# A change to a kernel

A Trainium2 kernel in raw Bass. Each change is traced through the code before it is run; then its result is given, and at the end why.

## The inputs

The reference program's inputs, by name, type and shape:

~~~text
x: float32 [4096, 128]
adj: float32 [4096, 4096]
L0_gnn_context: float32 [4096, 256]
L0_gnn_W_common: float32 [128, 256]
L0_gnn_w_left: float32 [128]
L0_gnn_b_left: float32 []
L0_gnn_w_right: float32 [128]
L0_gnn_b_right: float32 []
L0_ffn_Wr: float32 [128, 8]
L0_ffn_br: float32 [8]
L0_ffn_ln_g: float32 [8, 128]
L0_ffn_ln_b: float32 [8, 128]
L0_ffn_W1: float32 [8, 128, 512]
L0_ffn_b1: float32 [8, 512]
L0_ffn_W2: float32 [8, 512, 128]
L0_ffn_b2: float32 [8, 128]
~~~

## The kernel

This version passes the check below. Parts that the changes do not touch are left out, as marked.

~~~python
import concourse.bass as bass
from concourse import mybir
from contextlib import ExitStack
FP32 = mybir.dt.float32
FP32R = mybir.dt.float32r
U32 = mybir.dt.uint32
ALU = mybir.AluOpType
BF16 = mybir.dt.bfloat16
I32 = mybir.dt.int32
U8 = mybir.dt.uint8
ACT = mybir.ActivationFunctionType
AX_X = mybir.AxisListType.X
P = 128
N = 4096
D = 128
T = N // P
KC = 256 // P
IT = 4
G = T // IT
GI = IT * P
JC = 512
C = N // JC
JB = JC // P
RING = 4
NB = N // P
E = 8
H = 512
HB = H // P
DA = D + 1
SLOPE = 0.2
EPS = 1e-5
CT = 4
PAIRS = 4
XT = 8
DEEP = 4
AHEAD = 4
EARLY_TESTS = 1
TEST_AHEAD = 3
W1_GROUP = 3
PW = D + 2
TR = 2 * P
REGION = N + TR
NT = 2 * N // TR + E - 1
EARLY = 16
UNROLL = 8
LAST = (NT - 1) // UNROLL
XS = 4
PADS = E * REGION
SPARE = NT - 2 * N // TR
class Count:
    def __init__(self, engine, sem):
        self.engine, self.sem, self.base, self.n = engine, sem, 0, 0
    def __call__(self, instruction):
        instruction.then_inc(self.sem, 1)
        self.n += 1
        self.wait()
    def mark(self, instruction):
        instruction.then_inc(self.sem, 1)
        self.n += 1
    def wait(self, but=0):
        self.engine.wait_ge(self.sem, self.base + self.n - but)
    def enter(self, i, per_step):
        self.outside, self.per_step = self.base + self.n, per_step
        self.base, self.n = self.outside + i * per_step, 0
    def leave(self, steps):
        assert self.n == self.per_step, (self.n, self.per_step)
        self.base, self.n = self.outside + steps * self.per_step, 0
def build(nc, x, adj, context, W_common, w_left, b_left, w_right, b_right,
          Wr, br, ln_g, ln_b, W1, b1, W2, b2, out):
    ctx = ExitStack()
    with ctx:
        def sb(name, shape, dt=FP32):
            return ctx.enter_context(nc.sbuf_tensor(name, shape, dt))
        def sem(name):
            return ctx.enter_context(nc.semaphore(name))
        routed_rows = nc.dram_tensor("routed_rows", (PADS + SPARE * TR, PW), FP32, kind="Internal").ap()
        results = nc.dram_tensor("results", (2 * N + (E + SPARE) * TR, D), FP32, kind="Internal").ap()
# ... lines 78 to 95 left out
        before = sb("before", [P, P], BF16)
        wc_sb = sb("w_common", [P, KC * P])
        wlr = sb("w_left_right", [P, 2])
        wck = sb("w_folded", [P, KC, 2])
        wrows = sb("w_folded_rows", [P, 2, KC * P])
# ... lines 101 to 109 left out
        half = sb("minus_half", [P, T])
        quarter_d, inverse_d, eps = (sb(n, [P, XT]) for n in ("quarter_d", "inverse_d", "eps"))
        wr_sb = sb("w_router", [P, E])
        br_row = sb("br_row", [P, E])
# ... lines 114 to 149 left out
        with ExitStack() as graph_layer:
            ring = graph_layer.enter_context(nc.sbuf_tensor("adj_ring", [P, RING, IT, JC], FP32))
        w1e = sb("w1_of_tile", [P, 2, 2, H], FP32R)
        hT = sb("hidden_T", [P, 2, HB, TR])
        xs = sb("tile_rows", [P, XS, 2, PW])
        yb = sb("y_biased", [P, 2, 2, D])
        xT_hi = sb("tile_T_high", [P, 2, TR], FP32R)
        xT_lo = sb("tile_T_low", [P, 2, TR], FP32R)
        sb("rest_of_ring", [P, RING * IT * JC - 2 * 2 * H - 2 * HB * TR - XS * 2 * PW - 2 * 2 * TR - 2 * 2 * D])
        res = ring[:].rearrange("p a b c -> p (a b c)").rearrange("p (k t d) -> p k t d", k=2, t=T)
        ps = ctx.enter_context(nc.psum_tensor("psum", [P, 8, 512], FP32))
        SUMS, TURN, Y_T, BETA = 0, 2, 6, 7
        MAXES = TURN + 1
        psH, psX, psY = 0, 4, (5, 7)
        ld_small, ld_x, ld_w1, ld_w2 = sem("ld_small"), [sem(f"ld_x{k}") for k in range(T // XT)], sem("ld_w1"), sem("ld_w2")
        ld_ctx = [sem(f"ld_ctx{k}") for k in range(T // CT)]
        ld_bias, ld_biases, ld_ln_rows = sem("ld_bias"), sem("ld_left_right_bias"), sem("ld_ln_rows")
        ln_cols_ps, ln_cols_ok, lefts = sem("ln_cols_ps"), sem("ln_cols_ok"), sem("lefts_done")
        adj_ld = [sem(f"adj_loaded{k}") for k in range(RING)]
        consts, rows_sb, dots = sem("consts_ready"), sem("folded_rows_sb"), sem("dots")
        dve_own, act_own, pool_own, pool_held = sem("dve_own"), sem("act_own"), sem("pool_own"), sem("pool_held")
        folded, folded_sb = sem("folded"), sem("folded_sb")
        ctxT_ps, ctxT_sb, ctxT_used = sem("ctxT_ps"), sem("ctxT_sb"), sem("ctxT_used")
        rowmax, maxes_ps, allmax, v_ready, beta_in, beta_ok = (
            sem(n) for n in ("rowmax", "row_maxima_everywhere", "allmax", "v_ready", "beta_in", "beta_row_ok"))
        brow_ps = sem("brow_ps")
        var_ready, rstd_ready = sem("var_ready"), sem("rstd_ready")
        tested_first, tested, turned, masked, p_free = (
            sem(n) for n in ("first_adj_tested", "adj_tested", "adj_turned", "masked", "p_free"))
        sums_free, first_sums = sem("sums_free"), sem("first_sums_done")
        y_ready, yT_ps, yT_sb, lg_ps, lg_in, lg_exp = (sem(n) for n in ("y_ready", "yT_ps", "yT_sb", "lg_ps", "lg_in", "lg_exp"))
        rden_ok, relu_ok, x_new, stats_ok, norm_ok = (sem(n) for n in ("rden_ok", "relu_ok", "x_new", "stats_ok", "norm_ok"))
        xn_ready, pay_ready, either_ok, rank_ps, slot_ok, scattered = (sem(n) for n in ("xn_ready", "pay_ready", "either_ok", "rank_ps", "slot_ok", "scattered"))
        lnb_ps, bias_ready, table_ok, pads_out = sem("lnb_ps"), sem("bias_ready"), sem("table_ok"), sem("pads_out")
        xs_ld = [sem(f"rows_loaded{k}") for k in range(XS)]
        x_turned, xT_sb = sem("x_turned"), sem("xT_sb")
        w1_high, w1_split, x_low = sem("w1_high"), sem("w1_split"), sem("x_low")
        w1_there, last_var, last_bias = sem("w1_there"), sem("last_var"), sem("last_bias")
# ... lines 188 to 198 left out
        def wait_tested(engine, n):
            if n < EARLY_TESTS:
                engine.wait_ge(tested_first, n + 1)
            else:
                engine.wait_ge(tested, n - EARLY_TESTS + 1)
        def by_group(rows):
            return rows.rearrange("p (g i) d -> p g (i d)", i=IT)
        def steps(engine, body, before):
            for k in range(EARLY):
                for serve in before.get(k, ()):
                    serve()
                body(k // UNROLL, k % UNROLL)
            for serve in before.get(EARLY, ()):
                serve()
            with engine.Fori(EARLY // UNROLL, LAST) as h:
                for q in range(UNROLL):
                    body(h, q)
            for q in range(NT - UNROLL * LAST):
                body(LAST, q)
        def shifted(h, q, d):
            return h + (q + d) // UNROLL, (q + d) % UNROLL
        def exists(h, q):
            return not (isinstance(h, int) and not 0 <= UNROLL * h + q < NT)
        block = ctx.enter_context(nc.Block())
        @block.sync
        def _(sp):
            def load(n):
                sp.dma_start(ring[:, n % RING], adj_v[n // C, n % C]).then_inc(adj_ld[n % RING], 16)
            def context_in(k):
                at = slice(CT * k, CT * (k + 1))
                sp.dma_start(by_group(ctx_sb[:, at]), context_v[:, k * CT // IT:(k + 1) * CT // IT]).then_inc(ld_ctx[k], 16)
            def x_in(k):
                at = slice(XT * k, XT * (k + 1))
                sp.dma_start(by_group(xt[:, at]), x_v[:, k * XT // IT:(k + 1) * XT // IT]).then_inc(ld_x[k], 16)
            for k in range(4):
                context_in(k)
# ... lines 235 to 259 left out
            def pads(e0, e1):
                sp.wait_ge(pads_known, 1)
                for e in range(e0, e1):
                    at = sp.value_load(pad_at[0:1, e:e + 1], min_val=e * REGION, max_val=e * REGION + N)
                    sp.dma_start(routed_rows[bass.ds(at, TR)].rearrange("(a p) w -> p a w", p=P), padt[:, 2 * e:2 * e + 2]).then_inc(pads_out, 16)
            def all_rows_out():
                sp.wait_ge(pads_out, 16 * E)
                sp.wait_ge(table_ok, 2)
                sp.wait_ge(scattered, 16 * 2 * T)
# ... lines 269 to 271 left out
            def rows_in(h, q):
                if not (isinstance(h, int) and UNROLL * h + q < XS):
                    sp.wait_ge(row_info, UNROLL * h + (q + 1 - XS))
                at = sp.value_load(table[0:1, 1, bass.ds(UNROLL * h + q, 1)], min_val=0, max_val=PADS + (SPARE - 1) * TR)
                sp.dma_start(xs[:, q % XS], routed_rows[bass.ds(at, TR)].rearrange("(a p) w -> p a w", p=P)).then_inc(xs_ld[q % XS], 16)
# ... lines 277 to 289 left out
        def _(pool):
# ... lines 291 to 297 left out
            nc.gpsimd.affine_select(out=ident[:], in_=ones[:], compare_op=ALU.is_equal, fill=0.0, base=0,
                                    pattern=[[-1, P]], channel_multiplier=1).then_inc(consts, 2)
            nc.gpsimd.memset(half[:], -0.5).then_inc(consts, 1)
            nc.gpsimd.affine_select(out=before[:], in_=onesb[:], compare_op=ALU.is_gt, fill=0.0, base=0,
                                    pattern=[[1, P]], channel_multiplier=-1).then_inc(consts, 1)
            for t, pattern, base, mult in ((iota8[:], [[1, E]], 0, 0), (region0[:], [[REGION, E]], 0, 0), (carry[:], [[REGION, E]], 0, 0),
                                           (kk[:], [[1, NT]], 0, 0)):
                nc.gpsimd.iota(t, pattern=pattern, base=base, channel_multiplier=mult,
                               allow_small_or_imprecise_dtypes=True).then_inc(consts, 1)
            nc.gpsimd.iota(dest[:], pattern=[[1, T], [N, 2]], base=0, channel_multiplier=T,
                           allow_small_or_imprecise_dtypes=True).then_inc(consts, 1)
            nc.gpsimd.iota(padt[:, :, D], pattern=[[P, 2 * E]], base=2 * N + TR * E, channel_multiplier=1,
                           allow_small_or_imprecise_dtypes=True).then_inc(spares_set, 1)
            def moments(v, m, n, ready, k, times=None):
                own.mark(nc.gpsimd.tensor_tensor(m[0], v[1], v[4], ALU.add))
# ... lines 313 to 327 left out
            def x_moments(k):
                pool.wait_ge(x_stats, k + 1)
                at = slice(XT * k, XT * (k + 1))
                moments([stats[:, at, n] for n in range(6)], [ms[:, n, at] for n in range(8)], XT, x_norm_ok, 2 * k - 2,
                        xh[:, at, D])
            pool.wait_ge(consts, 3)
            pool.wait_ge(var_ready, 1)
            nc.gpsimd.tensor_tensor(ms[:, 5, 0:XT], ms[:, 4, 0:XT], half[:, 0:XT], ALU.pow).then_inc(rstd_ready, 1)
            pool.wait_ge(v_ready, 2)
            x_moments(1)
            def carry_wait(done):
                pool.wait_ge(pool_held, done + 1)
                nc.gpsimd.tensor_tensor(held[:, 0:1], held[:, 0:1], held[:, 0:1], ALU.mult).then_inc(pool_held, 1)
            nc.gpsimd.memset(held[:, 0:1], 0.0).then_inc(pool_held, 1)
            def post_moments(g, k):
                pool.wait_ge(stats_ok, 2 * g + (k + 1))
                moments([post_stats[:, k, :, n] for n in range(6)], [pm[:, k, n] for n in range(8)], IT, norm_ok, 4 * g + 2 * k)
            def scatter(g, i):
                for k in range(2):
                    pool.indirect_dma_start(out=routed_rows, out_offset=bass.IndirectOffsetOnAxis(ap=slot[:, i, k:k + 1], axis=0),
                                            in_=pay[:, i, k], in_offset=None).then_inc(scattered, 16)
            def add_to_x(g):
                pool.wait_ge(relu_ok, g + 1)
                nc.gpsimd.tensor_tensor(xt[:, bass.ds(IT * g, IT)], xt[:, bass.ds(IT * g, IT)], y1[:], ALU.add).then_inc(x_new, 1)
            def destinations(g, done=None):
                own(nc.gpsimd.tensor_copy(pay[:, :, :, D], dest[:, bass.ds(IT * g, IT)]))
                pool.wait_ge(xn_ready, g + 1)
                pool.wait_ge(slot_ok, g + 1)
                carry_wait(g if done is None else done)
            def post(g):
# ... lines 358 to 361 left out
                if g == 2:
                    pool.wait_ge(spares_out, 16)
                    nc.gpsimd.iota(padt[:, :, D], pattern=[[P, 2 * E]], base=2 * N, channel_multiplier=1,
                                   allow_small_or_imprecise_dtypes=True).then_inc(consts, 1)
                if g:
                    scatter(g - 1, 2)
# ... lines 368 to 378 left out
            def low_w1(e):
                at = slice(e * H, (e + 1) * H)
                pool.wait_ge(w1_high, e + 1)
                nc.gpsimd.tensor_tensor(w1[:, at], w1[:, at], w1_hi[:, at], ALU.subtract).then_inc(w1_split, 1)
            def last_power(k):
                pool.wait_ge(last_var, k + 1)
                nc.gpsimd.tensor_tensor(pm[:, k, 6], pm[:, k, 3], half[:, 0:IT], ALU.pow).then_inc(norm_ok, 2)
# ... lines 386 to 390 left out
            pool.dma_start(ln_rows[2 * E:2 * E + E * HB], b1.rearrange("e (j p) -> (e j) p", p=P)).then_inc(ld_ln_rows, 16)
            pool.dma_start(br_row[:], br.rearrange("(a e) -> a e", a=1).broadcast_to([P, E])).then_inc(ld_bias, 16)
            pool.dma_start(b2_row[:], b2.rearrange("(a e) d -> a (e d)", a=1).broadcast_to([P, E * D])).then_inc(ld_bias, 16)
            for g in range(G - 1):
                post(g)
# ... lines 396 to 400 left out
            ROWS_AT = 5
            def second_power():
                pool.wait_ge(scattered, 16 * 2 * IT * (G - 1))
                last_power(1)
            def last_rows():
                destinations(G - 1, G - 1 + ROWS_AT)
                scatter(G - 1, 0)
                scatter(G - 1, 1)
            def last_rows_too():
                scatter(G - 1, 2)
                scatter(G - 1, 3)
            def send(h, q):
                pool.wait_ge(y_gated, UNROLL * h + (q + 1))
                carry_wait(UNROLL * h + (q + G - (1 if isinstance(h, int) and UNROLL * h + q < ROWS_AT else 0)))
                for a in range(2):
                    pool.indirect_dma_start(out=results, out_offset=bass.IndirectOffsetOnAxis(ap=dq[:, q, a:a + 1], axis=0),
                                            in_=yo[:, q, a], in_offset=None).then_inc(sent[q], 16)
            steps(pool, send, {2: (second_power,), ROWS_AT: (last_rows,), ROWS_AT + 1: (last_rows_too,)})
        @block.scalar
        def _(act):
            own = Count(act, act_own)
            def test(n):
                act.wait_ge(adj_ld[n % RING], 16 * (n // RING + 1))
                if n >= RING:
                    act.wait_ge(turned, n - RING + 1)
                for k in range(2):
                    at = slice(k * IT // 2, (k + 1) * IT // 2)
                    last = nc.scalar.activation(mring[:, n % RING, at], ring[:, n % RING, at], ACT.Sign)
                last.then_inc(tested, 1)
            act.dma_start(wc_sb[:], W_common).then_inc(ld_small, 16)
            for col, w in ((1, w_right), (0, w_left)):
                act.dma_start(wlr[:, col:col + 1], w.rearrange("(h o) -> h o", o=1)).then_inc(ld_small, 16)
            for col, b in ((0, b_left), (1, b_right)):
                act.dma_start(blr[:, col:col + 1], b.rearrange("(a o) -> a o", a=1).broadcast_to([P, 1])).then_inc(ld_biases, 16)
            act.wait_ge(folded, 2)
            nc.scalar.activation(wrows[:].rearrange("p o k -> p (o k)"), ps[:, 4], ACT.Copy).then_inc(rows_sb, 1)
            for n in range(PAIRS):
                act.wait_ge(ctxT_ps, n + 1)
                if n >= 2:
                    act.wait_ge(ctxT_used, n - 1)
                nc.scalar.activation(ctxT[:, n % 2], ps[:, 5 + n % 2], ACT.Copy).then_inc(ctxT_sb, 1)
            act.wait_ge(allmax, 1)
            nc.scalar.activation(xh[:, :, D], lr[:, 1], ACT.Exp, bias=rmax[:, 3:4], scale=SLOPE).then_inc(v_ready, 1)
            nc.scalar.activation(wv[:], lr[:, 1], ACT.Exp, bias=rmax[:, 2:3], scale=1.0 - SLOPE).then_inc(v_ready, 1)
            def beta_exp(g):
                act.wait_ge(brow_ps, g + 1)
                if g >= 2:
                    act.wait_ge(masked, (g - 1) * NB)
                nc.scalar.activation(beta_row[:, g % 2], ps[:, BETA], ACT.Exp, scale=SLOPE - 1.0).then_inc(beta_ok, 1)
            def save_sums(g):
                for k, (s, n) in enumerate(((first_sums, g + 1), (p_free, (g + 1) * NB))):
                    act.wait_ge(s, n)
                    nc.scalar.activation(gsum[:, 2 * k:2 * k + 2].rearrange("p b d -> p (b d)"),
                                         ps[:, SUMS + k, 0:2 * DA], ACT.Copy).then_inc(sums_free, 1)
            def post_relu(g):
                act.wait_ge(rden_ok, g + 1)
                for i in range(IT):
                    last = nc.scalar.activation(y1[:, i], gsum[:, i, 0:D], ACT.Relu, scale=rden[:, i:i + 1])
                last.then_inc(relu_ok, 1)
            def post_norm(g, last=False):
                if last:
                    act.wait_ge(last_bias, 1)
                else:
                    act.wait_ge(norm_ok, 4 * g + 2)
                for i in range(IT):
                    last = nc.scalar.activation(y1[:, i], xt[:, bass.ds(IT * g + i, 1)].rearrange("p a d -> p (a d)"), ACT.Identity,
                                                scale=pm[:, 0, 6, i:i + 1], bias=pm[:, 0, 7, i:i + 1])
                last.then_inc(y_ready, 1)
            def post_T(g):
                act.wait_ge(yT_ps, g + 1)
                nc.scalar.activation(yT[:], ps[:, Y_T], ACT.Copy).then_inc(yT_sb, 1)
            def post_tokens(g, last=False):
                if last:
                    act.wait_ge(last_bias, 2)
                else:
                    act.wait_ge(norm_ok, 4 * g + 4)
                for i in range(IT):
                    last = nc.scalar.activation(pay[:, i, 0, 0:D], y1[:, i], ACT.Identity,
                                                scale=pm[:, 1, 6, i:i + 1], bias=pm[:, 1, 7, i:i + 1])
                own(last)
                nc.scalar.activation(pay[:, :, 1, 0:D], pay[:, :, 0, 0:D], ACT.Copy).then_inc(xn_ready, 1)
            def post_exp(g):
                act.wait_ge(lg_in, g + 1)
                nc.scalar.activation(lg[:], lgs[:], ACT.Exp).then_inc(lg_exp, 1)
            def normal_x(k):
                act.wait_ge(x_norm_ok, 2 * k)
                for t in range(XT * k, XT * (k + 1)):
                    nc.scalar.activation(xh[:, t, 0:D], xt[:, t], ACT.Identity, scale=ms[:, 6, t:t + 1], bias=ms[:, 7, t:t + 1]).then_inc(xh_ok, 1)
            def scale_w1(e):
                act.wait_ge(lnb_ps, e + 1)
                at = slice(e * H, (e + 1) * H)
                nc.scalar.activation(w1[:, at], w1[:, at], ACT.Copy, scale=gcol[:, e:e + 1]).then_inc(w1_scaled, 1)
            def high_w1(e):
                act.wait_ge(w1_scaled, e + 1)
                at = slice(e * H, (e + 1) * H)
                nc.scalar.activation(w1_hi[:, at].bitcast(FP32R), w1[:, at], ACT.Copy).then_inc(w1_high, 1)
            services = {0: (save_sums,), 1: (post_relu,), 3: (post_norm,), 4: (post_T,), 5: (post_exp,), 6: (post_tokens,)}
            def ln_columns():
                act.wait_ge(ln_cols_ps, 1)
                nc.scalar.activation(ln_cols[:], ps[:, BETA, 0:2 * E + E * HB], ACT.Copy).then_inc(ln_cols_ok, 1)
            def first_group():
                for n in (1, 2):
# ... lines 503 to 513 left out
            def group(g):
                for c in range(C):
                    if g * C + c + TEST_AHEAD < G * C:
                        test(g * C + c + TEST_AHEAD)
                    for serve in services.get(c, ()):
                        serve(g - 1)
                    if g == 2 and c == 1:
                        ln_columns()
                    if c == 3 and g < G - 1:
                        beta_exp(g + 1)
                    if c >= 6 and 0 <= 2 * (g - W1_GROUP) + c - 6 < E:
                        scale_w1(2 * (g - W1_GROUP) + c - 6)
                        high_w1(2 * (g - W1_GROUP) + c - 6)
# ... lines 527 to 531 left out
            def turn_out(h, q):
                if not (isinstance(h, int) and UNROLL * h + q < 2):
                    act.wait_ge(h_ps, UNROLL * h + (q - 1))
                act.wait_ge(x_turned, UNROLL * h + (q + 1))
                nc.scalar.activation(xT_hi[:, q % 2], ps[:, psX, 0:TR], ACT.Copy).then_inc(xT_sb, 1)
            def gelu(h, q):
                e = act.value_load(table[0:1, 0, bass.ds(UNROLL * h + q, 1)], min_val=0, max_val=E - 1)
                if not (isinstance(h, int) and UNROLL * h + q < 2):
                    act.wait_ge(y_ps, UNROLL * h + (q - 1))
                act.wait_ge(h_ps, UNROLL * h + (q + 1))
                for j in range(HB):
                    last = nc.scalar.activation(hT[:, q % 2, j], ps[:, psH + 2 * (q % 2) + j // 2, (j % 2) * TR:(j % 2 + 1) * TR],
                                                ACT.Gelu, bias=b1c[:, bass.ds(e * HB + j, 1)])
                last.then_inc(h_gelu, 1)
            def gate(h, q):
                act.wait_ge(y_added, UNROLL * h + (q + 1))
                for a in range(2):
                    last = nc.scalar.activation(yo[:, q, a], yb[:, q % 2, a], ACT.Copy, scale=gq[:, q, a:a + 1])
                last.then_inc(y_gated, 1)
            act.wait_ge(bias_ready, E // 2)
# ... lines 552 to 555 left out
            def step(h, q):
                gelu(h, q)
                if exists(h, q + 2):
                    turn_out(*shifted(h, q, 2))
                if exists(h, q - 1):
                    gate(*shifted(h, q, -1))
            between = {2: (lambda: post_norm(G - 1, last=True),),
                       3: (lambda: post_T(G - 1),),
                      5: (lambda: post_exp(G - 1),),
                      6: (lambda: post_tokens(G - 1, last=True),),
                      EARLY: (lambda: act.wait_ge(table_ok, 2),)}
            steps(act, step, between)
            gate((NT - 1) // UNROLL, (NT - 1) % UNROLL)
        @block.vector
        def _(dve):
            own = Count(dve, dve_own)
            def centre(a, n):
                v = [stats[:, a:a + n, k] for k in range(6)]
                m = [ms[:, k, a:a + n] for k in range(6)]
                own.mark(nc.vector.tensor_tensor(m[0], v[1], v[4], ALU.add))
                own.mark(nc.vector.tensor_tensor(m[1], v[1], v[4], ALU.subtract))
                own(nc.vector.tensor_tensor(m[2], v[2], v[5], ALU.add))
                own.mark(nc.vector.tensor_scalar(m[3], m[0], 0.5, None, ALU.mult))
                own(nc.vector.tensor_tensor(m[5], m[1], m[1], ALU.mult))
                own(nc.vector.scalar_tensor_tensor(m[0], m[5], D / 4.0, m[2], ALU.mult, ALU.add))
                nc.vector.tensor_scalar(m[4], m[0], 1.0 / D, EPS, ALU.mult, ALU.add).then_inc(var_ready, 1)
            dve.wait_ge(folded, 1)
            nc.vector.tensor_copy(wck[:].rearrange("p k o -> p (k o)"), ps[:, 1, 0:2 * KC]).then_inc(folded_sb, 1)
            def stats_of(t):
                dve.wait_ge(ld_x[t // XT], 16)
                for t in range(t, t + XT // 2):
                    own.mark(nc.vector.bn_stats(stats[:, t], xt[:, t]))
                if (t + 1) % XT == 0:
                    own.wait()
                    nc.vector.memset(hold[:], 0.0).then_inc(x_stats, 1)
            def first_normal():
                dve.wait_ge(rstd_ready, 1)
                dve.wait_ge(v_ready, 1)
                own(nc.vector.tensor_tensor(ms[:, 6, 0:XT], ms[:, 5, 0:XT], xh[:, 0:XT, D], ALU.mult))
            def normal(t):
                nc.vector.tensor_scalar(xh[:, t, 0:D], xt[:, t], ms[:, 3, t:t + 1], ms[:, 6, t:t + 1],
                                        ALU.subtract, ALU.mult).then_inc(xh_first, 1)
            def test(n):
                dve.wait_ge(adj_ld[n % RING], 16 * (n // RING + 1))
                for k in range(2):
                    at = slice(k * IT // 2, (k + 1) * IT // 2)
                    ins = nc.vector.tensor_scalar(mring[:, n % RING, at], ring[:, n % RING, at], 0.0, None, ALU.is_gt)
                ins.then_inc(tested_first, 1)
            def dot(t, o):
                own.mark(nc.vector.scalar_tensor_tensor(junk[:, t % 2], ctx_sb[:, t], 1.0, wrows[:, o], ALU.mult, ALU.mult,
                                                        accum_out=lr[:, o, t:t + 1]))
                own.wait(1)
            def left_of(t):
                dot(t, 0)
                if t % XT == XT - 1:
                    at = slice(t + 1 - XT, t + 1)
                    own.wait()
                    nc.vector.tensor_scalar(lR[:, at], lr[:, 0, at], rmax[:, 4:5], 0.0, ALU.add, ALU.max).then_inc(lefts, 1)
            dve.wait_ge(rows_sb, 1)
            for t in range(2 * PAIRS, T):
                if t == 20:
                    stats_of(0)
                    stats_of(XT // 2)
                    centre(0, XT)
                if t % CT == 0:
                    dve.wait_ge(ld_ctx[t // CT], 16)
                dot(t, 1)
            dve.wait_ge(ctxT_used, PAIRS)
            own.mark(nc.vector.tensor_copy(lr[:, 1, 0:2 * PAIRS],
                                           ps[:, 0, 0:4 * PAIRS].rearrange("p (t o) -> p o t", o=2)[:, 1]))
            dve.wait_ge(ld_biases, 2 * 16)
            own.mark(nc.vector.tensor_tensor(rmax[:, 5:6], blr[:, 0:1], blr[:, 1:2], ALU.add))
# ... lines 628 to 639 left out
            def post_sums(g):
                dve.wait_ge(sums_free, 2 * g + 2)
                nc.vector.reciprocal(rden[:], gsum[:, :, D]).then_inc(rden_ok, 1)
            def post_stats_of(g, k, i):
                if i == 0:
                    dve.wait_ge(y_ready if k else x_new, g + 1)
                    nc.vector.memset(hold[:], 0.0)
                for n in (i, i + 1):
                    ins = nc.vector.bn_stats(post_stats[:, k, n], y1[:, n] if k else xt[:, IT * g + n])
                    own.mark(ins)
                if i == 2:
                    own.wait()
                    nc.vector.memset(hold[:], 0.0).then_inc(stats_ok, 1)
            def post_logits(g):
                dve.wait_ge(lg_ps, g + 1)
                own.mark(nc.vector.tensor_tensor(lg[:], ps[:, Y_T, 0:IT * E].rearrange("p (i e) -> p i e", i=IT),
                                                 br_row[:].unsqueeze(1).broadcast_to([P, IT, E]), ALU.add))
            def post_logits_max(g):
                own.wait()
                own(nc.vector.tensor_reduce(rtop[:], lg[:], AX_X, ALU.max))
                nc.vector.tensor_tensor(lgs[:], lg[:], rtop[:].unsqueeze(2).broadcast_to([P, IT, E]), ALU.subtract).then_inc(lg_in, 1)
            def post_top(g):
                dve.wait_ge(lg_exp, g + 1)
                nc.vector.memset(hold[:], 0.0)
                for i in range(IT):
                    own.mark(nc.vector.max(top[:, i], lg[:, i]))
            def post_which(g):
                own.wait()
                nc.vector.memset(hold[:], 0.0)
                for i in range(IT):
                    own.mark(nc.vector.max_index(topi[:, i], top[:, i], lg[:, i]))
                own.mark(nc.vector.tensor_tensor(rtop[:], top[:, :, 0], top[:, :, 1], ALU.add))
            def post_chosen(g):
                dve.wait_ge(norm_ok, 4 * g + 3)
                own.wait()
                own.mark(nc.vector.reciprocal(rtop[:], rtop[:]))
                own(nc.vector.tensor_tensor(chosen[:], iota8[:].unsqueeze(1).unsqueeze(1).broadcast_to([P, IT, 2, E]),
                                            topi[:, :, 0:2].unsqueeze(3).broadcast_to([P, IT, 2, E]), ALU.is_equal))
                nc.vector.tensor_tensor(either[:], chosen[:, :, 0], chosen[:, :, 1], ALU.add).then_inc(either_ok, 1)
                own.mark(nc.vector.tensor_tensor(pay[:, :, :, D + 1], top[:, :, 0:2],
                                                 rtop[:].unsqueeze(2).broadcast_to([P, IT, 2]), ALU.mult))
            def post_slots(g):
                dve.wait_ge(rank_ps, g + 1)
                own(nc.vector.tensor_tensor(place[:], ps[:, Y_T, 64:64 + IT * E].rearrange("p (i e) -> p i e", i=IT),
                                            carry[:].unsqueeze(1).broadcast_to([P, IT, E]), ALU.add))
                own.mark(nc.vector.tensor_tensor(carry[:], carry[:], ps[:, Y_T, 64 + IT * E:64 + IT * E + E], ALU.add))
                own.mark(nc.vector.tensor_tensor(picked[:], chosen[:], place[:].unsqueeze(2).broadcast_to([P, IT, 2, E]), ALU.mult))
            def post_slots_out(g):
                own.wait()
                own(nc.vector.tensor_reduce(slotf[:], picked[:], AX_X, ALU.add))
                nc.vector.tensor_copy(slot[:], slotf[:]).then_inc(slot_ok, 1)
            def fold_b1(e):
                dve.wait_ge(lnb_ps, e + 2)
                at = slice(e * HB, (e + 2) * HB)
                nc.vector.tensor_tensor(b1c[:, at], b1c[:, at], ps[:, BETA, at], ALU.add).then_inc(bias_ready, 1)
            def post_x(g):
                dve.wait_ge(relu_ok, g + 1)
                rows = slice(IT * g, IT * (g + 1))
                nc.vector.tensor_tensor(xt[:, rows], xt[:, rows], y1[:], ALU.add).then_inc(x_new, 1)
            def post_moments(g, k):
                post_stats_of(g, k, 0)
                post_stats_of(g, k, 2)
                v = [post_stats[:, k, :, n] for n in range(6)]
                m = [pm[:, k, n] for n in range(8)]
                own.mark(nc.vector.tensor_tensor(m[0], v[1], v[4], ALU.add))
                own.mark(nc.vector.tensor_tensor(m[1], v[1], v[4], ALU.subtract))
                own(nc.vector.tensor_tensor(m[2], v[2], v[5], ALU.add))
                own.mark(nc.vector.tensor_scalar(m[5], m[0], -0.5, None, ALU.mult))
                own(nc.vector.tensor_tensor(m[3], m[1], m[1], ALU.mult))
                own(nc.vector.scalar_tensor_tensor(m[4], m[3], D / 4.0, m[2], ALU.mult, ALU.add))
                nc.vector.tensor_scalar(m[3], m[4], 1.0 / D, EPS, ALU.mult, ALU.add).then_inc(last_var, 1)
            def post_bias(g, k):
                m = [pm[:, k, n] for n in range(8)]
                dve.wait_ge(norm_ok, 4 * g + (2 * k + 2))
                nc.vector.tensor_tensor(m[7], m[5], m[6], ALU.mult).then_inc(last_bias, 1)
            def count_tiles(over):
                own(nc.vector.tensor_tensor(ntile[:, 0], carry[:], region0[:], ALU.subtract))
                own(nc.vector.tensor_scalar(ntile_i[:, 0], ntile[:, 0], float(over), None, ALU.add))
                own(nc.vector.tensor_scalar(ntile_i[:, 1], ntile_i[:, 0], TR.bit_length() - 1, None, ALU.logical_shift_right))
                own(nc.vector.tensor_copy(ntile[:, 1], ntile_i[:, 1]))
            def first_sums_of_tiles():
                own.mark(nc.vector.tensor_scalar(ntile[:, 2], ntile[:, 1], -float(TR), float(REGION), ALU.mult, ALU.add))
                own(nc.vector.tensor_copy(ntile[:, 3, 0:1], ntile[:, 1, 0:1]))
                sum_tiles(1, E // 2)
            def sum_tiles(e0, e1):
                for e in range(e0, e1):
                    own(nc.vector.tensor_tensor(ntile[:, 3, e:e + 1], ntile[:, 3, e - 1:e], ntile[:, 1, e:e + 1], ALU.add))
            def compare_tiles(n):
                shape = [P, E, n]
                own(nc.vector.tensor_tensor(cmp[:, 0, :, 0:n], kk[:, 0:n].unsqueeze(1).broadcast_to(shape),
                                            ntile[:, 3].unsqueeze(2).broadcast_to(shape), ALU.is_ge))
                own(nc.vector.tensor_tensor(cmp[:, 1, :, 0:n], cmp[:, 0, :, 0:n], ntile[:, 2].unsqueeze(2).broadcast_to(shape), ALU.mult))
                for k in range(2):
                    own.mark(nc.vector.tensor_reduce(tab[:, k, 0:n], cmp[:, k, :, 0:n].rearrange("p e n -> p n e"), AX_X, ALU.add))
            def fill_table(k0, n):
                own.wait()
                own.mark(nc.vector.scalar_tensor_tensor(tab[:, 2, 0:n], kk[:, 0:n], float(TR), tab[:, 1, 0:n], ALU.mult, ALU.add))
                own(nc.vector.tensor_scalar(table[:, 0, k0:k0 + n], tab[:, 0, 0:n], float(E - 1), None, ALU.min))
            def take_early():
                own(nc.vector.tensor_tensor(taken[:, 1, 0:E], ntile[:, 3], ntile[:, 1], ALU.subtract))
                own(nc.vector.tensor_scalar(taken[:, 2, 0:E], taken[:, 1, 0:E], -1.0, float(EARLY), ALU.mult, ALU.add))
                own.mark(nc.vector.memset(taken[:, 0, E:E + 1], 0.0))
                own(nc.vector.scalar_tensor_tensor(taken[:, 0, 0:E], taken[:, 2, 0:E], 0.0, ntile[:, 1], ALU.max, ALU.min))
            def fill_early():
                fill_table(0, EARLY)
                nc.vector.tensor_copy(table[:, 1, 0:EARLY], tab[:, 2, 0:EARLY]).then_inc(table_ok, 1)
# ... lines 746 to 752 left out
            LN_STATS = {0: 8, 1: 12, 6: 16, 7: 20, 12: 24, 13: 28}
            def turned_mask(b):
                return ps[:, TURN + b // JB % RING].bitcast(U8).rearrange("p (i k) -> p k i", k=JB)[:, b % JB]
            LEFT_AT = (1, 5, 7, 9, 14, 16, 17, 21)
            def group(g):
                for b in range(NB):
                    B = g * NB + b
                    if g == 0:
                        if b < XT:
                            normal(b)
                        if b in LN_STATS:
                            stats_of(LN_STATS[b])
                    elif b in services:
                        services[b](g - 1)
                    if g < 3 and (b >= 16 if g == 0 else b in LEFT_AT):
                        if g == 0 and b % 2 == 0:
                            left_of(XT + (b - 16) // 2)
                        if g:
                            left_of(XT * (g + 1) + LEFT_AT.index(b))
                    if g == G - 1 and b in early_table:
                        early_table[b]()
                    if b == 28 and 0 <= g - W1_GROUP < E // 2:
                        fold_b1(2 * (g - W1_GROUP))
                    if b % JB == 0:
                        dve.wait_ge(turned, B // JB + 1)
                    if b == 0:
                        dve.wait_ge(beta_ok, g + 1)
                    if B >= DEEP:
                        dve.wait_ge(p_free, B + 1 - DEEP)
                    nc.vector.scalar_tensor_tensor(pbuf[:, b % DEEP], beta_row[:, g % 2], wv[:, b:b + 1],
                                                   turned_mask(b), ALU.max, ALU.mult).then_inc(masked, 1)
            dve.wait_ge(v_ready, 2)
            for g in range(G):
                if g == 1:
                    dve.wait_ge(ld_bias, 3 * 16)
                    dve.wait_ge(consts, 9)
                group(g)
            post_sums(G - 1)
            def count_last():
                own.wait()
                nc.vector.tensor_copy(pad_at[:], carry[:]).then_inc(pads_known, 1)
                count_tiles(TR - 1)
                own(nc.vector.tensor_tensor(ntile[:, 1], ntile[:, 1], taken[:, 0, 0:E], ALU.subtract))
                own(nc.vector.tensor_tensor(taken[:, 1, 0:E], taken[:, 0, 1:E + 1], taken[:, 0, 0:E], ALU.subtract))
            def sum_last():
                sum_tiles(E // 2, E)
                own(nc.vector.scalar_tensor_tensor(ntile[:, 2], taken[:, 1, 0:E], float(TR), ntile[:, 2], ALU.mult, ALU.add))
            def fill_last():
                fill_table(EARLY, NT - EARLY)
                nc.vector.scalar_tensor_tensor(table[:, 1, EARLY:NT], taken[:, 0, 0:1].broadcast_to([P, NT - EARLY]), float(TR),
                                               tab[:, 2, 0:NT - EARLY], ALU.mult, ALU.add).then_inc(table_ok, 1)
                dve.wait_ge(table_ok, 2)
            def fetch_w1(h, q):
                e = dve.value_load(table[0:1, 0, bass.ds(UNROLL * h + q, 1)], min_val=0, max_val=E - 1)
                if not (isinstance(h, int) and UNROLL * h + q < 2):
                    dve.wait_ge(h_ps, UNROLL * h + (q - 1))
                nc.vector.tensor_copy(w1e[:, q % 2, 0], w1_hi[:, bass.ds(e * H, H)])
                nc.vector.tensor_copy(w1e[:, q % 2, 1], w1[:, bass.ds(e * H, H)]).then_inc(w1_there, 1)
            def low_part(h, q):
                dve.wait_ge(xT_sb, UNROLL * h + (q + 1))
                nc.vector.tensor_tensor(xT_lo[:, q % 2], ps[:, psX, 0:TR], xT_hi[:, q % 2].bitcast(FP32), ALU.subtract).then_inc(x_low, 1)
            def info(h, q):
                if not (isinstance(h, int) and h == 0):
                    dve.wait_ge(sent[q], 32 * h)
                dve.wait_ge(xs_ld[q % XS], 16 * (UNROLL // XS) * h + 16 * (q // XS + 1))
                nc.vector.tensor_copy(dq[:, q], xs[:, q % XS, :, D])
                nc.vector.tensor_copy(gq[:, q], xs[:, q % XS, :, D + 1]).then_inc(row_info, 1)
            def out_y(h, q):
                e = dve.value_load(table[0:1, 0, bass.ds(UNROLL * h + q, 1)], min_val=0, max_val=E - 1)
                dve.wait_ge(y_ps, UNROLL * h + (q + 1))
                if not (isinstance(h, int) and UNROLL * h + q < 2):
                    dve.wait_ge(y_gated, UNROLL * h + (q - 1))
                nc.vector.tensor_tensor(yb[:, q % 2], ps[:, psY[q % 2], 0:2 * D].rearrange("p (a d) -> p a d", a=2),
                                        b2_row[:, bass.ds(e * D, D)].unsqueeze(1).broadcast_to([P, 2, D]), ALU.add).then_inc(y_added, 1)
            wait_tested(dve, G * C - 1)
            dve.wait_ge(table_ok, 1)
# ... lines 829 to 835 left out
            def step(h, q):
                info(h, q)
                if exists(h, q - 1):
                    out_y(*shifted(h, q, -1))
                if exists(h, q + 2):
                    fetch_w1(*shifted(h, q, 2))
                    low_part(*shifted(h, q, 2))
            def serve(*at):
                return [lambda b=b: services[b](G - 1) for b in at]
            between = {2: (lambda: post_bias(G - 1, 0),), 3: (lambda: post_moments(G - 1, 1),),
                      4: serve(22, 23), 5: (lambda: post_bias(G - 1, 1), *serve(25, 26, 27)), 6: serve(30, 31),
                      7: (count_last,), 8: (first_sums_of_tiles,), 9: (sum_last,),
                       10: (lambda: compare_tiles(NT - EARLY),), 11: (fill_last,)}
            steps(dve, step, between)
            out_y(LAST, NT - UNROLL * LAST - 1)
            for k in range(4):
                at = slice(8 * k, 8 * k + 8)
                dve.wait_ge(res_ld[k], 32)
                own(nc.vector.tensor_tensor(res[:, 0, at], res[:, 0, at], res[:, 1, at], ALU.add))
                nc.vector.tensor_tensor(res[:, 0, at], res[:, 0, at], xt[:, at], ALU.add).then_inc(summed, 1)
        @block.tensor
        def _(pe):
            pe.wait_ge(ld_small, 3 * 16)
            for k in range(KC):
                last = nc.tensor.matmul(ps[:, 1, 2 * k:2 * k + 2], wc_sb[:, k * P:(k + 1) * P], wlr[:], start=True, stop=True)
            last.then_inc(folded, 1)
            for o in range(2):
                last = nc.tensor.matmul(ps[:, 4, o * KC * P:(o + 1) * KC * P], wlr[:, o:o + 1].broadcast_to([P, P]), wc_sb[:],
                                        start=True, stop=True)
            last.then_inc(folded, 1)
            pe.wait_ge(folded_sb, 1)
            pe.wait_ge(consts, 2)
            def context_dot(n):
                pe.wait_ge(ctxT_sb, n + 1)
                for i in range(2):
                    for k in range(KC):
                        last = nc.tensor.matmul(ps[:, 0, 2 * (2 * n + i):2 * (2 * n + i) + 2],
                                                ctxT[:, n % 2, (2 * i + k) * P:(2 * i + k + 1) * P], wck[:, k],
                                                start=(k == 0), stop=(k == KC - 1))
                last.then_inc(ctxT_used, 1)
            for n in range(PAIRS):
                if n % 2 == 0:
                    pe.wait_ge(ld_ctx[2 * n // CT], 16)
                if n >= 2:
                    pe.wait_ge(ctxT_sb, n - 1)
                for i in range(2):
                    for k in range(KC):
                        last = nc.tensor.transpose(ps[:, 5 + n % 2, (2 * i + k) * P:(2 * i + k + 1) * P],
                                                   ctx_sb[:, 2 * n + i, k * P:(k + 1) * P], ident[:])
                last.then_inc(ctxT_ps, 1)
# ... lines 886 to 888 left out
            def beta_rows(g):
                if g == 0:
                    pe.wait_ge(beta_in, 1)
                if g >= 1:
                    pe.wait_ge(beta_ok, g)
                if g >= 2:
                    pe.wait_ge(lefts, g // 2)
                if g == 3:
                    pe.wait_ge(ln_cols_ok, 1)
                if 0 < g - W1_GROUP - 1 <= E // 2:
                    pe.wait_ge(bias_ready, g - W1_GROUP - 1)
                for i in range(IT):
                    last = nc.tensor.transpose(ps[:, BETA, i * P:(i + 1) * P],
                                               lR[:, g * IT + i:g * IT + i + 1].broadcast_to([P, P]), ident[:])
                last.then_inc(brow_ps, 1)
            def turn(n):
                wait_tested(pe, n)
                if n >= RING:
                    pe.wait_ge(masked, (n - RING + 1) * JB)
                for i in range(IT):
                    last = nc.tensor.transpose(ps[:, TURN + n % RING, i * P:(i + 1) * P],
                                               mring[:, n % RING, i].bitcast(FP32), ident[:])
                last.then_inc(turned, 1)
            def add_up(g, b):
                pe.wait_ge(masked, g * NB + (b + 1))
                if g == 0:
                    if b < XT:
                        pe.wait_ge(xh_first, b + 1)
                    else:
                        pe.wait_ge(xh_ok, b - XT + 1)
                for i in range(IT):
                    if b == 0 and i % 2 == 0 and g:
                        pe.wait_ge(sums_free, 2 * (g - 1) + (i // 2 + 1))
                    at = ps[:, SUMS + i // 2, (i % 2) * DA:(i % 2 + 1) * DA]
                    last = nc.tensor.matmul(at, pbuf[:, b % DEEP, i * P:(i + 1) * P], xh[:, b],
                                            start=(b == 0 and i % 2 == 0), stop=(b == NB - 1), skip_group_check=True)
                    if b == NB - 1 and i == 1:
                        last.then_inc(first_sums, 1)
                last.then_inc(p_free, 1)
            def post_T(g):
                pe.wait_ge(y_ready, g + 1)
                for i in range(IT):
                    last = nc.tensor.transpose(ps[:, Y_T, i * P:(i + 1) * P], y1[:, i], ident[:])
                last.then_inc(yT_ps, 1)
            def post_logits(g):
                pe.wait_ge(yT_sb, g + 1)
                for i in range(IT):
                    last = nc.tensor.matmul(ps[:, Y_T, i * E:(i + 1) * E], yT[:, i * P:(i + 1) * P], wr_sb[:], start=True, stop=True)
                last.then_inc(lg_ps, 1)
            def post_ranks(g):
                pe.wait_ge(either_ok, g + 1)
                at = ps[:, Y_T, 64:64 + (IT + 1) * E]
                nc.tensor.matmul(at[:, 0:IT * E], before[:], either[:].rearrange("p i e -> p (i e)"), start=True, stop=False,
                                 skip_group_check=True)
                for k in range(1, IT + 1):
                    last = nc.tensor.matmul(at[:, k * E:(IT + 1) * E], onesb[:], either[:, 0:IT + 1 - k].rearrange("p i e -> p (i e)"),
                                            start=False, stop=(k == IT), skip_group_check=True)
                last.then_inc(rank_ps, 1)
            def fold(e):
                if e == 0:
                    pe.wait_ge(ld_w1, 16)
                for j in range(HB):
                    last = nc.tensor.matmul(ps[:, BETA, e * HB + j:e * HB + j + 1],
                                            w1[:, e * H + j * P:e * H + (j + 1) * P], bcol[:, e:e + 1], start=True, stop=True)
                last.then_inc(lnb_ps, 1)
            def group(g):
                for b in range(NB):
                    if (b + AHEAD) % JB == 0 and g * NB + b + AHEAD < G * NB:
                        turn((g * NB + b + AHEAD) // JB)
                    add_up(g, b)
                    if g:
                        if b == 16:
                            post_T(g - 1)
                        if b == 18:
                            post_logits(g - 1)
                        if b == 27:
                            post_ranks(g - 1)
                    if g == 2 and b == 2:
                        pe.wait_ge(beta_ok, g + 1)
                        pe.wait_ge(ld_ln_rows, 3 * 16)
                        rows = 2 * E + E * HB
                        nc.tensor.transpose(ps[:, BETA, 0:rows], ln_rows[:], ident[0:rows, 0:rows]).then_inc(ln_cols_ps, 1)
                    if b == 10 and g < G - 1:
                        beta_rows(g + 1)
                    if b in (21, 22) and 0 <= g - W1_GROUP < E // 2:
                        if b == 21 and g < G - 1:
                            pe.wait_ge(beta_ok, g + 2)
                        fold(2 * (g - W1_GROUP) + b - 21)
            pe.wait_ge(rowmax, 1)
            nc.tensor.transpose(ps[:, MAXES, 0:P], rmax[:, 0:1].broadcast_to([P, P]), ident[:]).then_inc(maxes_ps, 1)
            beta_rows(0)
            turn(0)
            for g in range(G):
                group(g)
            def rows_T(h, q):
                pe.wait_ge(xs_ld[q % XS], 16 * (UNROLL // XS) * h + 16 * (q // XS + 1))
                if not (isinstance(h, int) and UNROLL * h + q < 1):
                    pe.wait_ge(x_low, UNROLL * h + q)
                for a in range(2):
                    last = nc.tensor.transpose(ps[:, psX, a * P:(a + 1) * P], xs[:, q % XS, a, 0:D], ident[:])
                last.then_inc(x_turned, 1)
            def up(h, q):
                pe.wait_ge(w1_there, UNROLL * h + (q + 1))
                pe.wait_ge(x_low, UNROLL * h + (q + 1))
                if not (isinstance(h, int) and UNROLL * h + q < 2):
                    pe.wait_ge(h_gelu, UNROLL * h + (q - 1))
                for j in range(HB):
                    at = ps[:, psH + 2 * (q % 2) + j // 2, (j % 2) * TR:(j % 2 + 1) * TR]
                    for n, (part, rows) in enumerate(((0, xT_hi), (0, xT_lo), (1, xT_hi))):
                        last = nc.tensor.matmul(at, w1e[:, q % 2, part, j * P:(j + 1) * P], rows[:, q % 2],
                                                start=(n == 0), stop=(n == 2))
                last.then_inc(h_ps, 1)
            def down(h, q):
                e = pe.value_load(table[0:1, 0, bass.ds(UNROLL * h + q, 1)], min_val=0, max_val=E - 1)
                pe.wait_ge(h_gelu, UNROLL * h + (q + 1))
                if not (isinstance(h, int) and UNROLL * h + q < 2):
                    pe.wait_ge(y_added, UNROLL * h + (q - 1))
                for a in range(2):
                    for j in range(HB):
                        last = nc.tensor.matmul(ps[:, psY[q % 2], a * D:(a + 1) * D], hT[:, q % 2, j, a * P:(a + 1) * P],
                                                w2[:, bass.ds(e * H + j * D, D)], start=(j == 0), stop=(j == HB - 1))
                last.then_inc(y_ps, 1)
# ... lines 1011 to 1016 left out
            def step(h, q):
                if exists(h, q + 2):
                    rows_T(*shifted(h, q, 2))
                if exists(h, q + 1):
                    up(*shifted(h, q, 1))
                down(h, q)
# ... lines 1023 to 1025 left out
_INS = ['x', 'adj', 'L0_gnn_context', 'L0_gnn_W_common', 'L0_gnn_w_left', 'L0_gnn_b_left', 'L0_gnn_w_right',
        'L0_gnn_b_right', 'L0_ffn_Wr', 'L0_ffn_br', 'L0_ffn_ln_g', 'L0_ffn_ln_b', 'L0_ffn_W1', 'L0_ffn_b1',
        'L0_ffn_W2', 'L0_ffn_b2']
def kernel(**inputs):
# ... lines 1030 to 1034 left out
    for name in _INS:
# ... lines 1036 to 1039 left out
        args.append(nc.dram_tensor(f"in_{name}", a.shape, mybir.dt.from_np(a.dtype), kind="ExternalInput").ap())
    args.append(nc.dram_tensor("out", (N, D), FP32, kind="ExternalOutput").ap())
# ... lines 1042 to 1045 left out
~~~

## The check

Each version is built for the chip and then run in the instruction-level simulator with its race detector on. The run must end, and the outputs must be finite and agree with the reference within bounds. A version can fail by a data race, a semaphore race, a deadlock, NaN or inf, wrong values, a read of memory that it has not written, or a refusal by the build. The simulator fills memory that was never written with NaN and refuses most reads of bytes that still belong to an earlier tile.

## Change 1, to the kernel above

~~~diff
--- before.py
+++ after.py
@@ -166,7 +166,7 @@
         ld_bias, ld_biases, ld_ln_rows = sem("ld_bias"), sem("ld_left_right_bias"), sem("ld_ln_rows")
         ln_cols_ps, ln_cols_ok, lefts = sem("ln_cols_ps"), sem("ln_cols_ok"), sem("lefts_done")
         adj_ld = [sem(f"adj_loaded{k}") for k in range(RING)]
-        consts, rows_sb, dots = sem("consts_ready"), sem("folded_rows_sb"), sem("dots")
+        consts, rows_sb = sem("consts_ready"), sem("folded_rows_sb")
         dve_own, act_own, pool_own, pool_held = sem("dve_own"), sem("act_own"), sem("pool_own"), sem("pool_held")
         folded, folded_sb = sem("folded"), sem("folded_sb")
         ctxT_ps, ctxT_sb, ctxT_used = sem("ctxT_ps"), sem("ctxT_sb"), sem("ctxT_used")
@@ -432,13 +432,15 @@
                 act.dma_start(wlr[:, col:col + 1], w.rearrange("(h o) -> h o", o=1)).then_inc(ld_small, 16)
             for col, b in ((0, b_left), (1, b_right)):
                 act.dma_start(blr[:, col:col + 1], b.rearrange("(a o) -> a o", a=1).broadcast_to([P, 1])).then_inc(ld_biases, 16)
-            act.wait_ge(folded, 2)
-            nc.scalar.activation(wrows[:].rearrange("p o k -> p (o k)"), ps[:, 4], ACT.Copy).then_inc(rows_sb, 1)
+            act.wait_ge(folded, 1)
+            nc.scalar.activation(wrows[:, 1], ps[:, 4, 0:KC * P], ACT.Copy).then_inc(rows_sb, 1)
             for n in range(PAIRS):
                 act.wait_ge(ctxT_ps, n + 1)
                 if n >= 2:
                     act.wait_ge(ctxT_used, n - 1)
                 nc.scalar.activation(ctxT[:, n % 2], ps[:, 5 + n % 2], ACT.Copy).then_inc(ctxT_sb, 1)
+            act.wait_ge(folded, 3)
+            nc.scalar.activation(wrows[:, 0], ps[:, 2, 0:KC * P], ACT.Copy).then_inc(rows_sb, 1)
             act.wait_ge(allmax, 1)
             nc.scalar.activation(xh[:, :, D], lr[:, 1], ACT.Exp, bias=rmax[:, 3:4], scale=SLOPE).then_inc(v_ready, 1)
             nc.scalar.activation(wv[:], lr[:, 1], ACT.Exp, bias=rmax[:, 2:3], scale=1.0 - SLOPE).then_inc(v_ready, 1)
@@ -579,7 +581,7 @@
                 own(nc.vector.tensor_tensor(m[5], m[1], m[1], ALU.mult))
                 own(nc.vector.scalar_tensor_tensor(m[0], m[5], D / 4.0, m[2], ALU.mult, ALU.add))
                 nc.vector.tensor_scalar(m[4], m[0], 1.0 / D, EPS, ALU.mult, ALU.add).then_inc(var_ready, 1)
-            dve.wait_ge(folded, 1)
+            dve.wait_ge(folded, 2)
             nc.vector.tensor_copy(wck[:].rearrange("p k o -> p (k o)"), ps[:, 1, 0:2 * KC]).then_inc(folded_sb, 1)
             def stats_of(t):
                 dve.wait_ge(ld_x[t // XT], 16)
@@ -606,6 +608,8 @@
                                                         accum_out=lr[:, o, t:t + 1]))
                 own.wait(1)
             def left_of(t):
+                if t == XT:
+                    dve.wait_ge(rows_sb, 2)
                 dot(t, 0)
                 if t % XT == XT - 1:
                     at = slice(t + 1 - XT, t + 1)
@@ -856,13 +860,14 @@
         @block.tensor
         def _(pe):
             pe.wait_ge(ld_small, 3 * 16)
+            def folded_row(o):
+                nc.tensor.matmul(ps[:, 2 + 2 * o, 0:KC * P], wlr[:, o:o + 1].broadcast_to([P, P]), wc_sb[:],
+                                 start=True, stop=True).then_inc(folded, 1)
+            folded_row(1)
             for k in range(KC):
                 last = nc.tensor.matmul(ps[:, 1, 2 * k:2 * k + 2], wc_sb[:, k * P:(k + 1) * P], wlr[:], start=True, stop=True)
             last.then_inc(folded, 1)
-            for o in range(2):
-                last = nc.tensor.matmul(ps[:, 4, o * KC * P:(o + 1) * KC * P], wlr[:, o:o + 1].broadcast_to([P, P]), wc_sb[:],
-                                        start=True, stop=True)
-            last.then_inc(folded, 1)
+            folded_row(0)
             pe.wait_ge(folded_sb, 1)
             pe.wait_ge(consts, 2)
             def context_dot(n):
@@ -977,6 +982,7 @@
             pe.wait_ge(rowmax, 1)
             nc.tensor.transpose(ps[:, MAXES, 0:P], rmax[:, 0:1].broadcast_to([P, P]), ident[:]).then_inc(maxes_ps, 1)
             beta_rows(0)
+            pe.wait_ge(rows_sb, 2)
             turn(0)
             for g in range(G):
                 group(g)
~~~

### Trace

1. The hunks in order.
 - Semaphore list: the semaphore `dots` is dropped.
 - Scalar: the wait on `folded` goes from 2 to 1, and the first copy now takes `ps[:, 4, 0:KC * P]` into `wrows[:, 1]`.
 - Scalar, after the four ctxT copies: new `act.wait_ge(folded, 3)`, copy of `ps[:, 2, 0:256]` into `wrows[:, 0]`, second increment of `rows_sb`.
 - Vector: the wait on `folded` before the `wck` copy goes from 1 to 2.
 - `left_of`: at `t == XT` a wait `rows_sb >= 2`.
 - Tensor: `folded_row(1)` to bank 4, then the two bank 1 matmuls, then `folded_row(0)` to bank 2, each of the three stages incrementing `folded`.
 - Tensor, before `turn(0)`: `pe.wait_ge(rows_sb, 2)`.

2. The name `dots`. No printed line other than the declaration uses it. Left-out lines could use it, and nothing printed settles that; the visible code has no reader, waiter or incrementer of it.

3. The values of `folded`. TensorE increments in program order: 1 after the bank 4 matmul, 2 after the second bank 1 matmul (KC = 2, the increment sits on `last`), 3 after the bank 2 matmul. The Trainium skill, on the TensorE page, states that matmuls start and complete in program order, so 1, 2 and 3 each have one meaning. Scalar's wait for 1 means bank 4 is complete. Vector's wait for 2 means bank 1 is complete. Scalar's wait for 3 means bank 2 is complete. All increments come from one ordered engine, so no wait can be met by a different one.

4. Are rows and columns matched? `folded_row(o)` writes `ps[:, 2 + 2 * o, 0:256]`: o = 1 gives bank 4 from `wlr[:, 1:2]`, which the DMA loop loads with `w_right`; o = 0 gives bank 2 from `wlr[:, 0:1]`, `w_left`. Before, the o = 0 half of bank 4 went to `wrows[:, 0]` and the o = 1 half to `wrows[:, 1]`. The new copies put bank 4 into `wrows[:, 1]` and bank 2 into `wrows[:, 0]`, the same contents. Shapes are [128, 256] on both sides: 1 KiB per partition in a 2 KiB bank, fp32, legal for ScalarE reading PSUM. The stationary broadcast [P, P] and the moving `wc_sb` of 256 columns are as before. All operands of these matmuls are covered by `ld_small >= 48`, which stays first.

5. PSUM banks at the start: does any pair of engines meet in one bank?
 - Scalar reads bank 4 while TensorE goes on to banks 1 and 2: different banks.
 - Vector reads bank 1 for `wck` while TensorE writes bank 2, and afterwards banks 5, 6 (transposes at `5 + n % 2`) and 0 (`context_dot`): different.
 - Scalar reads 5 and 6 under `ctxT_ps`, unchanged; the next TensorE write there waits on `ctxT_sb`.
 - Scalar reads bank 2 late, after the fourth ctxT copy. Meanwhile TensorE may write bank 0, then MAXES = 3 and BETA = 7, and Vector may read bank 0. Neither is bank 2.
 The next writer of bank 2 is `turn(0)`, TURN + 0. The added `pe.wait_ge(rows_sb, 2)` stands directly before it, so the read has finished. `turn(2)` writes bank 4 later in the same stream, and `rows_sb` = 2 also implies the bank 4 copy finished, because ScalarE is a strict FIFO and both increments are its own. Bank 5's next use is `turn(3)`, also behind that wait.

6. Does accumulation state matter? Every one of these matmuls has `start=True, stop=True`, and nothing accumulates across them. Bank 2's next contents come from transposes, and bank 1 gets `start` at b = 0 for i = 2. No open group in bank 2 or 4 is cleared.

7. Readers of `wrows`. The o = 1 dots, t = 8..31, follow `dve.wait_ge(rows_sb, 1)`, which now means exactly `wrows[:, 1]`. While those run, Scalar may write `wrows[:, 0]`, bytes 0..1023 of the row, and the dots read bytes 1024..2047: disjoint. The o = 0 dots run only from `left_of`. The printed calls are: g = 0, b = 16, 18, ..., 30 give t = 8..15; g = 1 gives 16..23; g = 2 gives 24..31. So t = 8 = XT is the first, and the wait for 2 precedes it; later ones follow on the same queue.
 Is there a `left_of(t)` for t below 8, in left-out lines 628 to 639? Bank 0 holds both columns for the first 2 * PAIRS = 8 tiles from `context_dot`, and the lr copy takes column 1 of it. `beta_rows(2)` waits `lefts >= 1`, meeting t = 8..15 with the first increment, so tiles 0..7 are not counted in `lefts`. That agrees with t = 8 being the first.

8. Is the waiting circular? Scalar: `folded` 1 needs only TensorE after `ld_small`, whose DMAs Scalar issued beforehand. TensorE then waits `folded_sb`, from Vector after `folded` 2, before Vector's `rows_sb` wait. The four pairs: ctxT_ps 1..4 from TensorE, ctxT_sb 1..4 from Scalar; `context_dot` increments `ctxT_used`, and Scalar waits 1 at n = 2 and 2 at n = 3, as before. Some of the loop's context_dot calls are left out, but they are unchanged, and the new wait on 3 comes after the loop. At that point `folded` is long 3, so the second copy runs without needing `allmax`. TensorE waits `rowmax`, sends the maxima, issues `beta_rows(0)`, then waits `rows_sb` 2, which precedes Scalar's `allmax` wait. No edge returns to `turn(0)`. Vector's new wait at g = 0, b = 16 is behind masks that already need `turn(0)`, so it is satisfied on arrival.

9. Ordering lost by the smaller waits. Scalar's former wait for `folded` 2 also covered the bank 1 matmuls, but Scalar's ctxT copies wait on `ctxT_ps`, which TensorE raises after them, and they touch only banks 5 and 6. The new copy's neighbour `xh[:, :, D]` reads `lr` and `rmax`, not `wrows`, so no read-after-write arises on ScalarE. Vector's next access to bank 1 is none; TensorE's reuse of bank 1 in `add_up` lies after `folded_sb`, waited on before.

10. Weighing. The riskiest new access is Scalar's late read of bank 2, shared with `turn(0)`; `pe.wait_ge(rows_sb, 2)` directly before `turn(0)` closes it. The late write of `wrows[:, 0]` is closed by the wait in `left_of` at t = 8. What remains open is only the unseen use of `dots` or of `left_of` below t = 8, neither suggested by printed lines. The forecast is that the version passes.

Verdict before the run: it passes the check (chance of passing: 93 in 100).

### Result

The version passed the check. It also gave the right result on a Trainium2 chip.

## Why change 1 passed

A near version failed with a data race:

~~~text
PsumBankConflict: PSUM bank conflict (core 0): Activation READ(psum) and the earlier PE WRITE(psum) both use PSUM bank 4, partitions 0-31, and nothing orders them: the earlier instruction is PE instruction #4 and engine Activation is only synchronized with PE instructions through #1.
Prior Instruction I-6726 :  PE Matmult out=[dt.float32@psum_set+2048:[[4096, 128], [1, 256]]] in=[dt.float32@w_common_set:[[256, 128], [1, 256]], dt.float32@w_left_right_set:[[2, 128], [0, 128]]] start_tensor_calc=True stop_tensor_calc=True tile_size=(128, 128) tile_position=(0, 0)  update:S[folded]++1
[cut]
~~~

From that version to this one:

~~~diff
--- before.py
+++ after.py
@@ -434,5 +434,5 @@
                 act.dma_start(blr[:, col:col + 1], b.rearrange("(a o) -> a o", a=1).broadcast_to([P, 1])).then_inc(ld_biases, 16)
             act.wait_ge(folded, 1)
-            nc.scalar.activation(wrows[:, 1], ps[:, 4, KC * P:2 * KC * P], ACT.Copy).then_inc(rows_sb, 1)
+            nc.scalar.activation(wrows[:, 1], ps[:, 4, 0:KC * P], ACT.Copy).then_inc(rows_sb, 1)
             for n in range(PAIRS):
                 act.wait_ge(ctxT_ps, n + 1)
@@ -441,5 +441,5 @@
                 nc.scalar.activation(ctxT[:, n % 2], ps[:, 5 + n % 2], ACT.Copy).then_inc(ctxT_sb, 1)
             act.wait_ge(folded, 3)
-            nc.scalar.activation(wrows[:, 0], ps[:, 4, 0:KC * P], ACT.Copy).then_inc(rows_sb, 1)
+            nc.scalar.activation(wrows[:, 0], ps[:, 2, 0:KC * P], ACT.Copy).then_inc(rows_sb, 1)
             act.wait_ge(allmax, 1)
             nc.scalar.activation(xh[:, :, D], lr[:, 1], ACT.Exp, bias=rmax[:, 3:4], scale=SLOPE).then_inc(v_ready, 1)
@@ -862,5 +862,5 @@
             pe.wait_ge(ld_small, 3 * 16)
             def folded_row(o):
-                nc.tensor.matmul(ps[:, 4, o * KC * P:(o + 1) * KC * P], wlr[:, o:o + 1].broadcast_to([P, P]), wc_sb[:],
+                nc.tensor.matmul(ps[:, 2 + 2 * o, 0:KC * P], wlr[:, o:o + 1].broadcast_to([P, P]), wc_sb[:],
                                  start=True, stop=True).then_inc(folded, 1)
             folded_row(1)
@@ -983,4 +983,5 @@
             nc.tensor.transpose(ps[:, MAXES, 0:P], rmax[:, 0:1].broadcast_to([P, P]), ident[:]).then_inc(maxes_ps, 1)
             beta_rows(0)
+            pe.wait_ge(rows_sb, 2)
             turn(0)
             for g in range(G):
~~~

The easiest place to break is the overlap this change creates: ScalarE starts its copy after `act.wait_ge(folded, 1)`, while TensorE may still be issuing the bank 1 matmuls and `folded_row(0)`. In this version `ps[:, 2 + 2 * o, 0:KC * P]` puts the o = 1 row in bank 4 and the o = 0 row in bank 2, so that copy meets no write in its bank.

The near version kept both rows in bank 4, at `o * KC * P`. Its message shows it: the PE write at element 2048 (4 x 512, bank 4, first half) is PE instruction #4, `folded_row(0)`, while Activation was synchronized only through #1, `folded_row(1)`. The columns were disjoint, but the message names the bank and partitions. The PSUM page of the Trainium skill states the same rule: TensorE writing and ScalarE reading one bank and quadrant at once collide, even on disjoint columns.

Moving the row to bank 2 creates a second duty. `turn(0)` writes `TURN + 0`, bank 2, so the late copy into `wrows[:, 0]` must end first; the added `pe.wait_ge(rows_sb, 2)` directly before `turn(0)` ensures that. The dots with o = 0 start at t = 8, behind `dve.wait_ge(rows_sb, 2)`.

The trace in hindsight. The forecast was right. Step 5 decided it: it set Scalar's bank 4 read against TensorE's writes to banks 1 and 2, which is the pair the near version got wrong, and then closed bank 2's reuse with the wait before `turn(0)`. Step 10 ranks the late bank 2 read as riskiest; the near run showed the early bank 4 read failing, which step 5 had covered. Steps 2, 7 and 8 rested partly on left-out lines: use of `dots`, a `left_of` below t = 8, and the `context_dot` calls. The pass settles that no left-out line needs the dropped name `dots` and that the start-up waits form no cycle; a `left_of` below t = 8 was not shown to fail.

To carry over. When a wait is lowered so a PSUM read starts before TensorE's later matmuls, check that each of those matmuls writes another bank or quadrant, not merely other columns, or is held behind the read by a wait. Then find the next writer of any bank newly used and the wait that holds it behind the read.
